# A change to a kernel

A Trainium2 kernel in raw Bass for eight cores. Each change is traced through the code before it is run; then its result is given, and at the end why.

## The inputs

From the reference program:

~~~python
kernel_name = 'mk_rec_standalone_d1_rec_r8_981db7'
_drawn_inputs = setup_inputs
def setup_inputs(seed: int=0):
    np.random.seed(seed)
    _w = jnp.asarray
    def _rec_inputs():
        import jax
        import jax.numpy as jnp
        _rk = jax.random.key(seed)
        r_query = -9.80646e-05 + 1.00041 * jax.random.normal(jax.random.fold_in(_rk, 1), (2048, 128), jnp.float32)
        r_keys = -9.97791e-05 + 0.999858 * jax.random.normal(jax.random.fold_in(_rk, 2), (2048, 200, 128), jnp.float32)
        r_mask = jax.random.randint(jax.random.fold_in(_rk, 3), (2048, 200), 0, 2, jnp.int32)
        return (r_query, r_keys, r_mask)
    r_query, r_keys, r_mask = _rec_inputs()
    def _L0_rec_setup():
        import jax, jax.numpy as jnp
        import numpy as np
        EMBED_DIM = 128
        HIDDEN_DIM = 64
        BATCH = 512
        SEQ_LEN = 200
        NEG_INF = -1000000000.0
        key = jax.random.key(seed)
        ks = jax.random.split(key, 9)
        d, h = (EMBED_DIM, HIDDEN_DIM)
        query = jax.random.normal(ks[0], (BATCH, d), dtype=jnp.float32)
        keys = jax.random.normal(ks[1], (BATCH, SEQ_LEN, d), dtype=jnp.float32)
        mask = jax.random.randint(ks[2], (BATCH, SEQ_LEN), 0, 2, dtype=jnp.int32)
        s1 = 1.0 / np.sqrt(4 * d)
        s2 = 1.0 / np.sqrt(h)
        W1 = jax.random.uniform(ks[3], (4 * d, h), jnp.float32, -s1, s1)
        b1 = jax.random.uniform(ks[4], (h,), jnp.float32, -s1, s1)
        W2 = jax.random.uniform(ks[5], (h, h), jnp.float32, -s2, s2)
        b2 = jax.random.uniform(ks[6], (h,), jnp.float32, -s2, s2)
        W3 = jax.random.uniform(ks[7], (h, 1), jnp.float32, -s2, s2)
        b3 = jax.random.uniform(ks[8], (1,), jnp.float32, -s2, s2)
        return {'query': query, 'keys': keys, 'mask': mask, 'W1': W1, 'b1': b1, 'W2': W2, 'b2': b2, 'W3': W3, 'b3': b3}
    _L0_rec_all = _L0_rec_setup()
    _L0_rec_in = {k: v for k, v in _L0_rec_all.items() if k in ('W1', 'b1', 'W2', 'b2', 'W3', 'b3')}
    del _L0_rec_all
    return {'r_query': r_query, 'r_keys': r_keys, 'r_mask': r_mask, 'L0_rec_W1': _L0_rec_in['W1'], 'L0_rec_b1': _L0_rec_in['b1'], 'L0_rec_W2': _L0_rec_in['W2'], 'L0_rec_b2': _L0_rec_in['b2'], 'L0_rec_W3': _L0_rec_in['W3'], 'L0_rec_b3': _L0_rec_in['b3']}
def setup_inputs(seed=0):
    import zlib
    import numpy as np
    out = dict(_drawn_inputs(seed))
    spreads = {}
    factors = {'L0_rec_b1': 8.0, 'L0_rec_b2': 2.989}
    for name, (base, spread) in spreads.items():
        noise = np.random.default_rng([zlib.crc32(name.encode()), seed]).standard_normal(out[name].shape)
        drawn = base * np.exp(spread * noise) if base else spread * noise
        out[name] = jnp.asarray(drawn.astype(out[name].dtype))
    for name, factor in factors.items():
        out[name] = (out[name] * factor).astype(out[name].dtype)
    return out
~~~

## The kernel

This version passes the check below.

~~~python
from contextlib import ExitStack
import numpy as np
import concourse.bass as bass
import concourse.mybir as mybir
from concourse.alu_op_type import AluOpType as ALU
F32 = mybir.dt.float32
BF16 = mybir.dt.bfloat16
I32 = mybir.dt.int32
ACT = mybir.ActivationFunctionType
AX = mybir.AxisListType
P = 128
NCORES = 8
TAKEN = 3e38
B, S, D, H = 2048 // NCORES, 200, 128, 64
CB = 16
NCH = B // CB
STEP = CB // 2
NSTEP = B // STEP
QT = 2 * S
RING = 6
LARGEST = 3.4e38
MASK_AFTER = 5
LOAD = 4
MASK_PARTS, MASK_BEFORE = (0, 3, 7, NCH), (None, 5, 8)
PIECES = [(0, 0, 4), (0, 4, 8), (0, 8, 12), (0, 12, 16), (1, 0, 8), (1, 8, 16)]
PARTS = 3
EXACT = NCH - 2
QUADS, R4 = 4, 4
QUAD_ORDER = (0, 2, 1, 3)
W1_AT, QT_AT, EARLY = 0, 4 * H, 4 * H + B
W2_AT = EARLY
W3_AT, B1_AT, B2_AT, B3_AT = (W2_AT + H + n for n in range(4))
SEL_AT = B3_AT + 1
NOT0_AT, IS2_AT = SEL_AT + R4, SEL_AT + R4 + 1
PARAMS = IS2_AT + 1
WE_ROWS = 128
WE_START = 96
WE_SINGLE = 16
BLOCK = 8
SLICES = (36, 42, 48, 54, 59, 64)
EXACT_AFTER = 8
BURST = 2
BANKS = 4
JUNK = 4
WARM = 7
OUT_PARTS = 2
SOFTMAX_OPS = [[[0], [], []], [[1], [], []], [[], [], []]]
LAST_OPS = [[[], [], [0]], [[], [1], []]]
def softmax_ops(n):
    return LAST_OPS if n == NCH - 1 else SOFTMAX_OPS
def l3_step(n):
    return min(2 * n + 3, NSTEP)
def broadcast_plan():
    units = [(n, u, q) for n in range(NCH) for u in range(2) for q in QUAD_ORDER]
    plan, place = [], 0
    while sum(map(len, plan)) < len(units):
        done = sum(map(len, plan))
        plan.append([k for k in range(done, min(done + BURST, len(units)))
                     if place >= 2 * l3_step(units[k][0]) + 4])
        place += 1
    return units, plan
UNITS, PLAN = broadcast_plan()
LAST_STEP = (len(PLAN) + 1) // 2
def units_at(t, place):
    return PLAN[2 * t + place] if 0 <= 2 * t + place < len(PLAN) else []
def row_of(k, j):
    _, u, q = UNITS[k]
    return STEP * (q // 2) + 4 * j + 2 * u + q % 2
HELPED = [113, 115, 117, 119, 121]
def summed_through(k):
    return 2 * (k + 1 - sum(x <= k for x in HELPED))
def bank_plan():
    plan, last = {}, {bank: None for bank in range(BANKS)}
    def take(use):
        bank = next(iter(last))
        plan[use] = bank, last.pop(bank)
        last[bank] = use
    for t in range(LAST_STEP):
        for n in range(NCH - 1):
            if t == l3_step(n):
                take(("scores", n))
        for k in units_at(t, 0):
            take(("unit", k))
        if t == NSTEP:
            last = {**{BANKS + x: None for x in range(4)}, **last}
            take(("scores", NCH - 1))
        for k in units_at(t, 1):
            take(("unit", k))
    return plan
BANK = bank_plan()
def build_program():
    nc = bass.Bass("TRN2", target_bir_lowering=False)
    keys = nc.dram_tensor("keys", (NCH, D, CB * S), F32, kind="ExternalInput").ap()
    params = nc.dram_tensor("params", (P, PARAMS), F32, kind="ExternalInput").ap()
    mask = nc.dram_tensor("mask", (QUADS * R4 * PARTS, NCH, S), I32, kind="ExternalInput").ap()
    out = nc.dram_tensor("out", (D, B), F32, kind="ExternalOutput").ap()
    with ExitStack() as ctx:
        def sb(name, shape, dt=F32):
            return ctx.enter_context(nc.sbuf_tensor(name, shape, dt))
        def ps(name):
            return ctx.enter_context(nc.psum_tensor(name, [P, 512], F32))
        def sem(name):
            return ctx.enter_context(nc.semaphore(name))
        ring = sb("ring", [P, RING, CB * S])
        we = sb("we", [P, B, H])
        par = sb("par", [P, PARAMS])
        mask_sb = sb("mask_sb", [P, NCH, S], I32)
        w_key = sb("w_key", [P, H])
        w_query = sb("w_query", [P, H])
        w3_sb = sb("w3_sb", [P, 2, 32])
        warm = sb("warm", [P, 512], BF16)
        sel = sb("sel", [P, 2, R4, H], BF16)
        sel_exact = sb("sel_exact", [P, 2, R4, H])
        taken = sb("taken", [P, 2])
        bias1 = sb("bias1", [P, B // 2])
        h1 = sb("h1", [P, 2, 2, QT])
        h2 = sb("h2", [P, 2, 2, 2, QT])
        lim = sb("lim", [P, 2, S], BF16)
        drop = sb("drop", [P, QUADS, 32], BF16)
        sc = sb("sc", [P, 2, S])
        pr = sb("pr", [P, 2, S])
        norm = sb("norm", [P, S])
        rinv = sb("rinv", [P, 2])
        nmax = sb("nmax", [P, 2])
        rsum = sb("rsum", [P, 2])
        high = sb("high", [P, S], BF16)
        rest = sb("rest", [P, S])
        middle = sb("middle", [P, S], BF16)
        parts = sb("parts", [P, 2, S], BF16)
        spare = [we[:, 8 * x:8 * x + 8, :].rearrange("p r h -> p (r h)")[:, 0:QT] for x in range(2 * len(HELPED))]
        help_prob, help_prod = spare[:len(HELPED)], spare[len(HELPED):]
        junk = sb("junk", [P, JUNK, S])
        out_t = sb("out_t", [P, B])
        w4 = par[:, W1_AT + 3 * H:W1_AT + 4 * H]
        q_t = par[:, QT_AT:QT_AT + B]
        w2 = par[:, W2_AT:W2_AT + H]
        ps_1 = [ps("ps_10"), ps("ps_11")]
        ps_2 = [ps("ps_20"), ps("ps_21")]
        ps_b = [ps(f"ps_b{i}") for i in range(BANKS)] + ps_2 + ps_1
        def l2_bank(t, half):
            return (ps_1 if t == NSTEP - 1 else ps_2)[half]
        early_loaded = sem("early_loaded")
        params_loaded = sem("params_loaded")
        mask_loaded = [sem(f"mask_loaded{i}") for i in range(len(MASK_BEFORE))]
        first_keys = [sem(f"first_keys{i}") for i in range(len(PIECES))]
        keys_loaded = [[sem(f"keys_loaded{i}_{x}") for x in range(CB // LOAD)] for i in range(RING)]
        w1_ready = sem("w1_ready")
        w1_copied = sem("w1_copied")
        qw_done = sem("qw_done")
        bias1_ready = sem("bias1_ready")
        cleared = sem("cleared")
        warm_ready = sem("warm_ready")
        mask_cleared = sem("mask_cleared")
        w3_ready = sem("w3_ready")
        sel_cleared = sem("sel_cleared")
        sel_ready = sem("sel_ready")
        taken_ready = sem("taken_ready")
        limits_ready = sem("limits_ready")
        we_rows = sem("we_rows")
        we_scaled = sem("we_scaled")
        we_slice = sem("we_slice")
        l1_done = sem("l1_done")
        relu1_done = sem("relu1_done")
        l2_done = sem("l2_done")
        relu2_done = sem("relu2_done")
        l3_done = sem("l3_done")
        drop_cleared = sem("drop_cleared")
        drop_ready = sem("drop_ready")
        max_ready = sem("max_ready")
        exp_done = sem("exp_done")
        rinv_ready = sem("rinv_ready")
        split = sem("split")
        parts_ready = sem("parts_ready")
        exact_cleared = sem("exact_cleared")
        sel_exact_ready = sem("sel_exact_ready")
        normalised = [sem(f"normalised{n}") for n in range(EXACT, NCH)]
        bc_done = sem("bc_done")
        rows_summed = sem("rows_summed")
        help_copied = sem("help_copied")
        help_product = sem("help_product")
        help_summed = sem("help_summed")
        stored = sem("stored")
        block = ctx.enter_context(nc.Block())
        @block.sync
        def _(sp):
            def load_mask(part):
                n0, n1 = MASK_PARTS[part:part + 2]
                for q in range(QUADS):
                    sp.dma_start(mask_sb[32 * q:32 * q + R4 * PARTS, n0:n1, :],
                                 mask[q * R4 * PARTS:(q + 1) * R4 * PARTS, n0:n1, :]).then_inc(mask_loaded[part], 16)
            sp.dma_start(par[:, 0:EARLY], params[:, 0:EARLY]).then_inc(early_loaded, 16)
            for i, (n, i0, i1) in enumerate(PIECES):
                sp.dma_start(ring[:, n, i0 * S:i1 * S], keys[n][:, i0 * S:i1 * S]).then_inc(first_keys[i], 16)
                if i == MASK_AFTER:
                    sp.wait_ge(mask_cleared, 1)
                    load_mask(0)
            for n in range(PIECES[-1][0] + 1, NCH):
                if n in MASK_BEFORE:
                    load_mask(MASK_BEFORE.index(n))
                for x in range(CB // LOAD):
                    if n >= RING:
                        sp.wait_ge(rows_summed, CB * (n - RING + 1) + LOAD * x)
                    part = slice(x * LOAD * S, (x + 1) * LOAD * S)
                    sp.dma_start(ring[:, n % RING, part], keys[n][:, part]).then_inc(keys_loaded[n % RING][x], 16)
            for part in range(OUT_PARTS):
                rows = slice(part * B // OUT_PARTS, (part + 1) * B // OUT_PARTS)
                sp.wait_ge(rows_summed, summed_through(rows.stop // 2 - 1))
                if rows.stop == B:
                    sp.wait_ge(help_summed, 2 * len(HELPED))
                sp.dma_start(out[:, rows], out_t[:, rows]).then_inc(stored, 16)
            sp.wait_ge(stored, 16 * OUT_PARTS)
        @block.gpsimd
        def _(pool):
            nc.gpsimd.memset(w3_sb[:, :, :], 0.0).then_inc(cleared, 1)
            nc.gpsimd.memset(sel[:, :, :, :], 0.0).then_inc(sel_cleared, 1)
            nc.gpsimd.memset(drop[:, :, :], 0.0).then_inc(drop_cleared, 1)
            nc.gpsimd.memset(mask_sb[:, :, :], 0).then_inc(mask_cleared, 1)
            pool.wait_ge(params_loaded, 16)
            nc.gpsimd.tensor_scalar(taken[:, 0:1], par[:, B3_AT:B3_AT + 1], TAKEN, 1.0, ALU.add, ALU.mult).then_inc(taken_ready, 1)
            nc.gpsimd.tensor_scalar(taken[:, 1:2], par[:, B3_AT:B3_AT + 1], TAKEN, -1.0, ALU.add, ALU.mult).then_inc(taken_ready, 1)
            def weights(h0, h1):
                for h in range(h0, h1):
                    ins = nc.gpsimd.tensor_scalar(we[:, WE_ROWS:, h], q_t[:, WE_ROWS:], w4[:, h:h + 1], w_key[:, h:h + 1],
                                                  ALU.mult, ALU.add)
                if h1 == H:
                    ins.then_inc(we_slice, 1)
            def split_parts(n):
                b = n % 2
                pool.wait_ge(rinv_ready, n + 1)
                if n >= 1:
                    pool.wait_ge(parts_ready, n)
                nc.gpsimd.tensor_scalar(norm[:, :], pr[:, b, :], rinv[:, b:b + 1], 1.0, ALU.mult, ALU.mult).then_inc(split, 1)
                nc.gpsimd.tensor_scalar(high[:, :], pr[:, b, :], rinv[:, b:b + 1], par[:, NOT0_AT:NOT0_AT + 1],
                                        ALU.mult, ALU.mult).then_inc(split, 1)
                pool.wait_ge(split, 4 * n + 2)
                nc.gpsimd.tensor_tensor(rest[:, :], norm[:, :], high[:, :], ALU.add).then_inc(split, 1)
                pool.wait_ge(split, 4 * n + 3)
                nc.gpsimd.tensor_scalar(middle[:, :], rest[:, :], par[:, IS2_AT:IS2_AT + 1], 1.0,
                                        ALU.mult, ALU.mult).then_inc(split, 1)
                pool.wait_ge(split, 4 * n + 4)
                if n >= 2:
                    pool.wait_ge(bc_done, 2 * QUADS * (n - 1))
                nc.gpsimd.tensor_tensor(parts[:, b, :], rest[:, :], middle[:, :], ALU.add).then_inc(parts_ready, 1)
            def normalise(n):
                pool.wait_ge(rinv_ready, n + 1)
                nc.gpsimd.tensor_scalar(norm[:, :], pr[:, n % 2, :], rinv[:, n % 2:n % 2 + 1], 1.0,
                                        ALU.mult, ALU.mult).then_inc(normalised[n - EXACT], 1)
            def products(k):
                x, n = HELPED.index(k), UNITS[k][0]
                pool.wait_ge(help_copied, x + 1)
                for j in range(2):
                    i = row_of(k, j)
                    nc.gpsimd.tensor_tensor(help_prod[x][:, j * S:(j + 1) * S],
                                            help_prob[x][:, j * S:(j + 1) * S],
                                            ring[:, n % RING, i * S:(i + 1) * S], ALU.mult).then_inc(help_product, 1)
            pool.wait_ge(w1_ready, 2)
            done = 0
            for n in range(NCH):
                upto = SLICES[n] if n < len(SLICES) else H
                if done < upto:
                    weights(done, upto)
                done = upto
                if n < EXACT:
                    split_parts(n)
                if n == EXACT_AFTER - 2:
                    nc.gpsimd.memset(sel_exact[:, :, :, :], 0.0).then_inc(exact_cleared, 1)
            normalise(EXACT)
            for k in HELPED:
                products(k)
        @block.scalar
        def _(act):
            act.dma_start(par[:, EARLY:], params[:, EARLY:]).then_inc(params_loaded, 16)
            act.wait_ge(params_loaded, 16)
            act.wait_ge(cleared, 1)
            for u in range(2):
                for j in range(2):
                    ins = nc.scalar.copy(w3_sb[j * H:(j + 1) * H, u, 2 * u + j:2 * u + j + R4 * (PARTS - 1) + 1:R4],
                                         par[j * H:(j + 1) * H, W3_AT:W3_AT + 1].to_broadcast([H, PARTS]))
            ins.then_inc(w3_ready, 1)
            act.wait_ge(qw_done, 1)
            nc.scalar.activation(bias1[:, :], ps_2[0][:, 0:B // 2], ACT.Identity,
                                 bias=par[:, B1_AT:B1_AT + 1]).then_inc(bias1_ready, 1)
            act.wait_ge(sel_cleared, 1)
            for q in range(QUADS):
                rows = slice(32 * q, 32 * (q + 1))
                ins = nc.scalar.copy(sel[rows, q % 2, :, :],
                                     par[rows, SEL_AT:SEL_AT + R4].unsqueeze(2).to_broadcast([32, R4, H]))
            ins.then_inc(sel_ready, 1)
            act.wait_ge(bias1_ready, 1)
            def relu1(t, j):
                k = 2 * t + j
                act.wait_ge(l1_done, k + 1)
                if t >= 2:
                    act.wait_ge(l2_done, 2 * (t - 1))
                for u in range(2):
                    ins = nc.scalar.activation(h1[:, t % 2, j, u * S:(u + 1) * S], ps_1[k % 2][:, u * S:(u + 1) * S],
                                               ACT.Relu, bias=bias1[:, 2 * k + u:2 * k + u + 1])
                ins.then_inc(relu1_done, 1)
            def relu2(t, half):
                n = t // 2
                act.wait_ge(l2_done, 2 * t + half + 1)
                if n >= 2:
                    act.wait_ge(l3_done, n - 1)
                nc.scalar.activation(h2[:, n % 2, t % 2, half, :], l2_bank(t, half)[:, 0:QT], ACT.Relu,
                                     bias=par[:, B2_AT:B2_AT + 1]).then_inc(relu2_done, 1)
            def exps(n):
                act.wait_ge(max_ready, n + 1)
                if n >= 2:
                    act.wait_ge(parts_ready, n - 1)
                nc.scalar.activation(pr[:, n % 2, 0:S], sc[:, n % 2, :], ACT.Exp, bias=nmax[:, n % 2:n % 2 + 1], scale=-1.0,
                                     accum_out=rsum[:, n % 2:n % 2 + 1]).then_inc(exp_done, 1)
            def drops():
                act.wait_ge(drop_cleared, 1)
                for q in range(QUADS):
                    rows = slice(32 * q, 32 * (q + 1))
                    ins = nc.scalar.mul(drop[rows, q, 0:R4 * PARTS].rearrange("p (x r) -> p x r", x=PARTS),
                                        par[rows, SEL_AT:SEL_AT + R4].unsqueeze(1).to_broadcast([32, PARTS, R4]),
                                        par[rows, IS2_AT:IS2_AT + 1])
                ins.then_inc(drop_ready, 1)
            def limits(n):
                if n == 0:
                    act.wait_ge(taken_ready, 2)
                if n in MASK_PARTS:
                    act.wait_ge(mask_loaded[MASK_PARTS.index(n)], 16 * QUADS)
                if n >= 2:
                    act.wait_ge(l3_done, n - 1)
                nc.scalar.activation(lim[:, n % 2, :], mask_sb[:, n, :], ACT.Relu, scale=taken[:, 1:2],
                                     bias=taken[:, 0:1]).then_inc(limits_ready, 1)
            def normalise(n):
                act.wait_ge(rinv_ready, n + 1)
                act.wait_ge(parts_ready, EXACT)
                nc.scalar.mul(rest[:, :], pr[:, n % 2, :], rinv[:, n % 2:n % 2 + 1]).then_inc(normalised[n - EXACT], 1)
            def help_copy(k):
                x = HELPED.index(k)
                act.wait_ge(bc_done, k + 1)
                nc.scalar.copy(help_prob[x], ps_b[BANK["unit", k][0]][:, 0:2 * S]).then_inc(help_copied, 1)
            def help_sum(k):
                x = HELPED.index(k)
                for j in range(2):
                    act.wait_ge(help_product, 2 * x + j + 1)
                    r = CB * UNITS[k][0] + row_of(k, j)
                    product = help_prod[x][:, j * S:(j + 1) * S]
                    nc.scalar.activation(product, product, ACT.Copy, accum_out=out_t[:, r:r + 1]).then_inc(help_summed, 1)
            for t in range(NSTEP):
                relu1(t, 0)
                if t == 0:
                    drops()
                relu1(t, 1)
                if t == l3_step(0) - 1:
                    limits(0)
                if t >= 1:
                    for n in range(NCH - 1):
                        if t == l3_step(n):
                            limits(n + 1)
                            exps(n)
                    relu2(t - 1, 0)
                    relu2(t - 1, 1)
            relu2(NSTEP - 1, 0)
            relu2(NSTEP - 1, 1)
            help_copy(113)
            exps(NCH - 1)
            normalise(NCH - 1)
            help_copy(115)
            help_sum(113)
            help_copy(117)
            help_sum(115)
            help_copy(119)
            help_sum(117)
            help_copy(121)
            help_sum(119)
            help_sum(121)
        @block.tensor
        def _(pe):
            pe.wait_ge(warm_ready, 1)
            for _ in range(WARM):
                pe.matmul(ps_b[0][:, :], warm[:, 0:P], warm[:, :], start=True, stop=True)
            pe.wait_ge(w1_ready, 2)
            for half in range(2):
                mm = pe.matmul(ps_2[0][half * H:(half + 1) * H, 0:B // 2], w_query[:, :], q_t[:, half:B:2],
                               start=True, stop=True)
            mm.then_inc(qw_done, 1)
            pe.wait_ge(params_loaded, 16)
            def layer1(t, j):
                k, n = 2 * t + j, t // 2
                i0 = 4 * k % CB
                if n <= PIECES[-1][0]:
                    for i, piece in enumerate(PIECES):
                        if piece[:2] == (n, i0):
                            pe.wait_ge(first_keys[i], 16)
                else:
                    pe.wait_ge(keys_loaded[n % RING][i0 // LOAD], 16 * (n // RING + (n % RING > PIECES[-1][0])))
                if 4 * k < WE_SINGLE:
                    pe.wait_ge(we_rows, k + 1)
                elif 4 * k < WE_ROWS and 4 * k % BLOCK == 0:
                    pe.wait_ge(we_rows, k + BLOCK // 4)
                elif 4 * k == WE_ROWS:
                    pe.wait_ge(we_slice, 1)
                if k >= 2:
                    pe.wait_ge(relu1_done, k - 1)
                for u in range(2):
                    for half in range(2):
                        r = 4 * k + 2 * u + half
                        i = r % CB
                        mm = pe.matmul(ps_1[k % 2][half * H:(half + 1) * H, u * S:(u + 1) * S], we[:, r, :],
                                       ring[:, n % RING, i * S:(i + 1) * S], start=True, stop=True)
                mm.then_inc(l1_done, 1)
            def layer2(t):
                pe.wait_ge(relu1_done, 2 * t + 2)
                for half in range(2):
                    if 1 <= t < NSTEP - 1:
                        pe.wait_ge(relu2_done, 2 * (t - 1) + half + 1)
                    for j in range(2):
                        mm = pe.matmul(l2_bank(t, half)[j * H:(j + 1) * H, 0:QT], w2[half * H:(half + 1) * H, :],
                                       h1[half * H:(half + 1) * H, t % 2, j, :], start=True, stop=True)
                    mm.then_inc(l2_done, 1)
            def free_bank(use, number):
                bank, former = BANK[use, number]
                if former and former[0] == "scores":
                    pe.wait_ge(max_ready, former[1] + 1)
                elif former and former[1] in HELPED:
                    pe.wait_ge(help_copied, HELPED.index(former[1]) + 1)
                elif former:
                    pe.wait_ge(rows_summed, summed_through(former[1]))
                elif bank == BANKS - 1:
                    pe.wait_ge(we_rows, WE_ROWS // 4)
                return ps_b[bank]
            def layer3(n):
                pe.wait_ge(relu2_done, 4 * (n + 1))
                if n == 0:
                    pe.wait_ge(w3_ready, 1)
                    pe.wait_ge(drop_ready, 1)
                pe.wait_ge(limits_ready, n + 1)
                bank = free_bank("scores", n)
                for q in range(QUADS):
                    pe.matmul(bank[32 * q:32 * (q + 1), 0:S], drop[:, q, :], lim[:, n % 2, :],
                              start=True, stop=False)
                for u in range(2):
                    for q in range(QUADS):
                        mm = pe.matmul(bank[32 * q:32 * (q + 1), 0:S], w3_sb[:, u, :],
                                       h2[:, n % 2, q // 2, q % 2, u * S:(u + 1) * S], start=False, stop=u == 1)
                mm.then_inc(l3_done, 1)
            def broadcast(units):
                for k in units:
                    if k == 0:
                        pe.wait_ge(sel_ready, 1)
                    n = UNITS[k][0]
                    if k % (2 * QUADS) == 0 and n < EXACT:
                        pe.wait_ge(parts_ready, n + 1)
                    elif k % (2 * QUADS) == 0:
                        pe.wait_ge(normalised[n - EXACT], 1)
                        pe.wait_ge(sel_exact_ready, QUADS)
                    formers = [BANK["unit", x][1] for x in units if x >= k]
                    if not (formers[0] and formers[-1] and formers[0][0] == formers[-1][0] == "unit" and len(formers) > 1
                            and HELPED[0] > formers[-1][1] > formers[0][1]):
                        free_bank("unit", k)
                for j in range(2):
                    for k in units:
                        n, u, q = UNITS[k]
                        pair = slice(64 * (q // 2), 64 * (q // 2 + 1))
                        one, probs = (sel, parts[pair, n % 2, :]) if n < EXACT else (sel_exact, (norm, rest)[n - EXACT][pair, :])
                        for half in range(2):
                            mm = pe.matmul(ps_b[BANK["unit", k][0]][half * H:(half + 1) * H, j * S:(j + 1) * S],
                                           one[pair, q % 2, 2 * u + j, :], probs, start=True, stop=True)
                        if j == 1:
                            mm.then_inc(bc_done, 1)
            for t in range(LAST_STEP):
                if t < NSTEP:
                    layer1(t, 0)
                    layer1(t, 1)
                for n in range(NCH - 1):
                    if t == l3_step(n):
                        layer3(n)
                if t == NSTEP - 1:
                    layer2(t - 1)
                    broadcast(units_at(t, 0))
                    layer2(t)
                    broadcast(units_at(t, 1))
                elif t == NSTEP:
                    broadcast(units_at(t, 0))
                    layer3(NCH - 1)
                    broadcast(units_at(t, 1))
                else:
                    broadcast(units_at(t, 0))
                    if 1 <= t < NSTEP:
                        layer2(t - 1)
                    broadcast(units_at(t, 1))
        @block.vector
        def _(dve):
            nc.vector.memset(warm[:, :], 0.0).then_inc(warm_ready, 1)
            dve.wait_ge(early_loaded, 16)
            w1 = [par[:, W1_AT + n * H:W1_AT + (n + 1) * H] for n in range(4)]
            w_key_ps = ps_b[BANKS - 1][:, 0:H]
            w4_ps = ps_b[BANKS - 1][:, H:2 * H]
            nc.vector.tensor_tensor(w_key_ps, w1[1], w1[2], ALU.subtract).then_inc(w1_copied, 1)
            nc.vector.tensor_copy(w4_ps, w4).then_inc(w1_copied, 1)
            nc.vector.tensor_tensor(w_query[:, :], w1[0], w1[2], ALU.add).then_inc(w1_ready, 1)
            nc.vector.tensor_tensor(w_key[:, :], w1[1], w1[2], ALU.subtract).then_inc(w1_ready, 1)
            dve.wait_ge(w1_copied, 2)
            def weights(k):
                for r in range(4 * k, 4 * k + 4):
                    ins = nc.vector.scalar_tensor_tensor(out=we[:, r, :], in0=w4, scalar=q_t[:, r:r + 1],
                                                         in1=w_key_ps,
                                                         op0=ALU.mult, op1=ALU.add)
                ins.then_inc(we_rows, 1)
            def block(r):
                return we[:, r:r + BLOCK, :]
            def scale(r):
                nc.vector.tensor_tensor(block(r), w4_ps.unsqueeze(1).to_broadcast([P, BLOCK, H]),
                                        q_t[:, r:r + BLOCK].unsqueeze(2).to_broadcast([P, BLOCK, H]),
                                        ALU.mult).then_inc(we_scaled, 1)
            def shift(r):
                dve.wait_ge(we_scaled, (r - WE_SINGLE) // BLOCK + 1)
                nc.vector.tensor_tensor(block(r), block(r), w_key_ps.unsqueeze(1).to_broadcast([P, BLOCK, H]),
                                        ALU.add).then_inc(we_rows, BLOCK // 4)
            def blocks(r0, r1):
                scale(r0)
                for r in range(r0, r1, BLOCK):
                    if r + BLOCK < r1:
                        scale(r + BLOCK)
                    shift(r)
            for k in range(WE_SINGLE // 4):
                weights(k)
            blocks(WE_SINGLE, WE_START)
            later = {6: (WE_START, WE_START + BLOCK), 7: (WE_START + BLOCK, WE_ROWS)}
            def exact_selection(q):
                if q == 0:
                    dve.wait_ge(exact_cleared, 1)
                rows = slice(32 * q, 32 * (q + 1))
                nc.vector.tensor_scalar(sel_exact[rows, q % 2, :, :],
                                        par[rows, SEL_AT:SEL_AT + R4].unsqueeze(2).to_broadcast([32, R4, H]),
                                        par[rows, IS2_AT:IS2_AT + 1], -1.0, ALU.mult, ALU.mult).then_inc(sel_exact_ready, 1)
            def softmax(n, op):
                b = n % 2
                if op == 0:
                    if EXACT_AFTER <= n < EXACT_AFTER + QUADS:
                        exact_selection(n - EXACT_AFTER)
                    dve.wait_ge(l3_done, n + 1)
                    if n >= 2:
                        dve.wait_ge(exp_done, n - 1)
                    nc.vector.tensor_scalar(sc[:, b, :], ps_b[BANK["scores", n][0]][:, 0:S], -1.0, LARGEST, ALU.mult, ALU.min,
                                            accum_out=nmax[:, b:b + 1]).then_inc(max_ready, 1)
                else:
                    dve.wait_ge(exp_done, n + 1)
                    nc.vector.reciprocal(rinv[:, b:b + 1], rsum[:, b:b + 1]).then_inc(rinv_ready, 1)
            def sum_rows(k):
                n = UNITS[k][0]
                bank = ps_b[BANK["unit", k][0]]
                dve.wait_ge(bc_done, k + 1)
                for j in range(2):
                    m = summed_through(k) - 2 + j
                    i = row_of(k, j)
                    if m >= JUNK:
                        dve.wait_ge(rows_summed, m - JUNK + 1)
                    nc.vector.scalar_tensor_tensor(
                        out=junk[:, m % JUNK, :], in0=ring[:, n % RING, i * S:(i + 1) * S],
                        scalar=1.0, in1=bank[:, j * S:(j + 1) * S], op0=ALU.mult, op1=ALU.mult,
                        accum_out=out_t[:, CB * n + i:CB * n + i + 1]).then_inc(rows_summed, 1)
            def softmax_at(place, x):
                for n in range(NCH):
                    since = place - 2 * l3_step(n)
                    for op in softmax_ops(n)[since][x] if 0 <= since < len(softmax_ops(n)) else []:
                        softmax(n, op)
            for t in range(LAST_STEP):
                for place in range(2):
                    ks = units_at(t, place)
                    for x in range(BURST + 1):
                        softmax_at(2 * t + place, x)
                        if x < len(ks) and ks[x] not in HELPED:
                            sum_rows(ks[x])
                    if 2 * t + place in later:
                        blocks(*later[2 * t + place])
    return nc
def kernel(r_query, r_keys, r_mask, L0_rec_W1, L0_rec_b1, L0_rec_W2, L0_rec_b2, L0_rec_W3, L0_rec_b3):
    from concourse.bass_utils import run_bass_kernel_spmd
    query, keys, mask = (np.asarray(a) for a in (r_query, r_keys, r_mask))
    w1, b1, w2, b2, w3, b3 = (np.asarray(a) for a in (L0_rec_W1, L0_rec_b1, L0_rec_W2, L0_rec_b2, L0_rec_W3, L0_rec_b3))
    place = np.arange(P) % 32
    sel = ((place[:, None] % R4 == np.arange(R4)) & (place[:, None] < R4 * PARTS)).astype(np.float32)
    not0 = np.where(place >= R4, -1.0, 0.0).astype(np.float32)[:, None]
    is2 = np.where(place >= 2 * R4, -1.0, 0.0).astype(np.float32)[:, None]
    w1_cols = w1.reshape(4, D, H).transpose(1, 0, 2).reshape(D, 4 * H)
    twice = [np.concatenate([a, a], axis=0) for a in (w2, w3.reshape(H, 1), b1.reshape(H, 1), b2.reshape(H, 1))]
    b3_col = np.repeat(b3.reshape(1, 1), P, axis=0)
    in_maps = []
    for core in range(NCORES):
        rows = slice(core * B, (core + 1) * B)
        keys_t = np.ascontiguousarray(keys[rows].reshape(NCH, CB, S, D).transpose(0, 3, 1, 2)).reshape(NCH, D, CB * S)
        params = np.concatenate([w1_cols, query[rows].T, *twice, b3_col, sel, not0, is2], axis=1)
        m = mask[rows].reshape(NCH, 2, 2, 2, 2, S).transpose(1, 4, 3, 2, 0, 5).reshape(QUADS, 1, R4, NCH, S)
        m = np.concatenate([m] * PARTS, axis=1).reshape(QUADS * PARTS * R4, NCH, S)
        in_maps.append({"keys": keys_t, "params": np.ascontiguousarray(params),
                        "mask": np.ascontiguousarray(m)})
    nc = build_program()
    res = run_bass_kernel_spmd(nc, in_maps, core_ids=list(range(NCORES)))
    return np.concatenate([res.results[core]["out"].T for core in range(NCORES)], axis=0)
~~~

## The check

Each version is built for the chip and then run in the instruction-level simulator with its race detector on. The run must end, and the outputs must be finite and agree with the reference within bounds. A version can fail by a data race, a semaphore race, a deadlock, NaN or inf, wrong values, a read of memory that it has not written, or a refusal by the build. The simulator fills memory that was never written with NaN and refuses most reads of bytes that still belong to an earlier tile.

## Change 1, to the kernel above

~~~diff
--- before.py
+++ after.py
@@ -44,48 +44,56 @@
 JUNK = 4
 WARM = 7
 OUT_PARTS = 2
-SOFTMAX_OPS = [[[0], [], []], [[1], [], []], [[], [], []]]
-LAST_OPS = [[[], [], [0]], [[], [1], []]]
+POOL_LIMITS = 8
+SOFTMAX_OPS = [[[0], [1], []]]
+LAST_OPS = {NCH - 2: [[[0], [], [1]]], NCH - 1: [[[0], [], [1]]]}
 def softmax_ops(n):
-    return LAST_OPS if n == NCH - 1 else SOFTMAX_OPS
-def l3_step(n):
-    return min(2 * n + 3, NSTEP)
+    return LAST_OPS.get(n, SOFTMAX_OPS)
+def l3_place(n):
+    return {NCH - 2: 61, NCH - 1: 65}.get(n, 4 * (n + 1) + 3)
+def first_place(n):
+    return 4 * (n + 2) + 2 if n < EXACT else 0
 def broadcast_plan():
     units = [(n, u, q) for n in range(NCH) for u in range(2) for q in QUAD_ORDER]
     plan, place = [], 0
     while sum(map(len, plan)) < len(units):
         done = sum(map(len, plan))
         plan.append([k for k in range(done, min(done + BURST, len(units)))
-                     if place >= 2 * l3_step(units[k][0]) + 4])
+                     if place >= first_place(units[k][0])])
         place += 1
     return units, plan
 UNITS, PLAN = broadcast_plan()
-LAST_STEP = (len(PLAN) + 1) // 2
-def units_at(t, place):
-    return PLAN[2 * t + place] if 0 <= 2 * t + place < len(PLAN) else []
+LAST_PLACE = len(PLAN)
+def units_at(place):
+    return PLAN[place] if place < len(PLAN) else []
 def row_of(k, j):
     _, u, q = UNITS[k]
     return STEP * (q // 2) + 4 * j + 2 * u + q % 2
-HELPED = [113, 115, 117, 119, 121]
+HELPED = [105, 108, 111, 114, 117, 120, 122]
 def summed_through(k):
     return 2 * (k + 1 - sum(x <= k for x in HELPED))
 def bank_plan():
-    plan, last = {}, {bank: None for bank in range(BANKS)}
-    def take(use):
+    plan, layers, units = {}, {BANKS + x: None for x in (2, 3, 1, 0)}, {bank: None for bank in range(BANKS)}
+    def take(last, use):
         bank = next(iter(last))
         plan[use] = bank, last.pop(bank)
         last[bank] = use
-    for t in range(LAST_STEP):
-        for n in range(NCH - 1):
-            if t == l3_step(n):
-                take(("scores", n))
-        for k in units_at(t, 0):
-            take(("unit", k))
-        if t == NSTEP:
-            last = {**{BANKS + x: None for x in range(4)}, **last}
-            take(("scores", NCH - 1))
-        for k in units_at(t, 1):
-            take(("unit", k))
+    for place in range(LAST_PLACE):
+        c, x = divmod(place, 4)
+        if x == 0 and c < NCH:
+            for k in range(4 * c, 4 * c + 4):
+                take(layers, ("layer1", k))
+        for n in range(NCH):
+            if place == l3_place(n):
+                take(layers, ("scores", n))
+        if place == 4 * NCH:
+            units = {**layers, **units}
+            layers = units
+        for k in units_at(place):
+            take(units, ("unit", k))
+        if x < 2 and c < NCH:
+            for half in range(2):
+                take(layers, ("layer2", 4 * c + 2 * x + half))
     return plan
 BANK = bank_plan()
 def build_program():
@@ -137,8 +145,8 @@
         ps_1 = [ps("ps_10"), ps("ps_11")]
         ps_2 = [ps("ps_20"), ps("ps_21")]
         ps_b = [ps(f"ps_b{i}") for i in range(BANKS)] + ps_2 + ps_1
-        def l2_bank(t, half):
-            return (ps_1 if t == NSTEP - 1 else ps_2)[half]
+        def bank_of(use, number):
+            return ps_b[BANK[use, number][0]]
         early_loaded = sem("early_loaded")
         params_loaded = sem("params_loaded")
         mask_loaded = [sem(f"mask_loaded{i}") for i in range(len(MASK_BEFORE))]
@@ -156,6 +164,7 @@
         sel_ready = sem("sel_ready")
         taken_ready = sem("taken_ready")
         limits_ready = sem("limits_ready")
+        pool_limits = sem("pool_limits")
         we_rows = sem("we_rows")
         we_scaled = sem("we_scaled")
         we_slice = sem("we_slice")
@@ -241,6 +250,12 @@
                 if n >= 2:
                     pool.wait_ge(bc_done, 2 * QUADS * (n - 1))
                 nc.gpsimd.tensor_tensor(parts[:, b, :], rest[:, :], middle[:, :], ALU.add).then_inc(parts_ready, 1)
+            def limits(n):
+                if n == POOL_LIMITS:
+                    pool.wait_ge(mask_loaded[-1], 16 * QUADS)
+                pool.wait_ge(l3_done, n - 1)
+                nc.gpsimd.tensor_scalar(lim[:, n % 2, :], mask_sb[:, n, :], 0, taken[:, 0:1],
+                                        ALU.is_equal, ALU.mult).then_inc(pool_limits, 1)
             def normalise(n):
                 pool.wait_ge(rinv_ready, n + 1)
                 nc.gpsimd.tensor_scalar(norm[:, :], pr[:, n % 2, :], rinv[:, n % 2:n % 2 + 1], 1.0,
@@ -262,10 +277,13 @@
                 done = upto
                 if n < EXACT:
                     split_parts(n)
+                if POOL_LIMITS <= n + 2 < NCH:
+                    limits(n + 2)
                 if n == EXACT_AFTER - 2:
                     nc.gpsimd.memset(sel_exact[:, :, :, :], 0.0).then_inc(exact_cleared, 1)
+            products(105)
             normalise(EXACT)
-            for k in HELPED:
+            for k in HELPED[1:]:
                 products(k)
         @block.scalar
         def _(act):
@@ -293,7 +311,7 @@
                 if t >= 2:
                     act.wait_ge(l2_done, 2 * (t - 1))
                 for u in range(2):
-                    ins = nc.scalar.activation(h1[:, t % 2, j, u * S:(u + 1) * S], ps_1[k % 2][:, u * S:(u + 1) * S],
+                    ins = nc.scalar.activation(h1[:, t % 2, j, u * S:(u + 1) * S], bank_of("layer1", k)[:, u * S:(u + 1) * S],
                                                ACT.Relu, bias=bias1[:, 2 * k + u:2 * k + u + 1])
                 ins.then_inc(relu1_done, 1)
             def relu2(t, half):
@@ -301,7 +319,7 @@
                 act.wait_ge(l2_done, 2 * t + half + 1)
                 if n >= 2:
                     act.wait_ge(l3_done, n - 1)
-                nc.scalar.activation(h2[:, n % 2, t % 2, half, :], l2_bank(t, half)[:, 0:QT], ACT.Relu,
+                nc.scalar.activation(h2[:, n % 2, t % 2, half, :], bank_of("layer2", 2 * t + half)[:, 0:QT], ACT.Relu,
                                      bias=par[:, B2_AT:B2_AT + 1]).then_inc(relu2_done, 1)
             def exps(n):
                 act.wait_ge(max_ready, n + 1)
@@ -341,34 +359,36 @@
                     r = CB * UNITS[k][0] + row_of(k, j)
                     product = help_prod[x][:, j * S:(j + 1) * S]
                     nc.scalar.activation(product, product, ACT.Copy, accum_out=out_t[:, r:r + 1]).then_inc(help_summed, 1)
-            for t in range(NSTEP):
-                relu1(t, 0)
-                if t == 0:
-                    drops()
-                relu1(t, 1)
-                if t == l3_step(0) - 1:
-                    limits(0)
-                if t >= 1:
-                    for n in range(NCH - 1):
-                        if t == l3_step(n):
-                            limits(n + 1)
-                            exps(n)
-                    relu2(t - 1, 0)
-                    relu2(t - 1, 1)
-            relu2(NSTEP - 1, 0)
-            relu2(NSTEP - 1, 1)
-            help_copy(113)
+            for c in range(NCH):
+                if c >= 2:
+                    exps(c - 2)
+                for g in range(4):
+                    relu1(2 * c + g // 2, g % 2)
+                    if c == g == 0:
+                        drops()
+                    if g == 1 and 1 <= c <= POOL_LIMITS:
+                        limits(c - 1)
+                for t in (2 * c, 2 * c + 1):
+                    for half in range(2):
+                        relu2(t, half)
+                    if t == 2 * NCH - 2:
+                        exps(NCH - 2)
+            help_copy(105)
+            help_sum(105)
+            help_copy(108)
             exps(NCH - 1)
             normalise(NCH - 1)
-            help_copy(115)
-            help_sum(113)
+            help_copy(111)
+            help_sum(108)
+            help_copy(114)
+            help_sum(111)
             help_copy(117)
-            help_sum(115)
-            help_copy(119)
+            help_sum(114)
+            help_copy(120)
             help_sum(117)
-            help_copy(121)
-            help_sum(119)
-            help_sum(121)
+            help_copy(122)
+            help_sum(120)
+            help_sum(122)
         @block.tensor
         def _(pe):
             pe.wait_ge(warm_ready, 1)
@@ -395,41 +415,48 @@
                     pe.wait_ge(we_rows, k + BLOCK // 4)
                 elif 4 * k == WE_ROWS:
                     pe.wait_ge(we_slice, 1)
-                if k >= 2:
-                    pe.wait_ge(relu1_done, k - 1)
+                bank = free_bank("layer1", k)
                 for u in range(2):
                     for half in range(2):
                         r = 4 * k + 2 * u + half
                         i = r % CB
-                        mm = pe.matmul(ps_1[k % 2][half * H:(half + 1) * H, u * S:(u + 1) * S], we[:, r, :],
+                        mm = pe.matmul(bank[half * H:(half + 1) * H, u * S:(u + 1) * S], we[:, r, :],
                                        ring[:, n % RING, i * S:(i + 1) * S], start=True, stop=True)
                 mm.then_inc(l1_done, 1)
             def layer2(t):
                 pe.wait_ge(relu1_done, 2 * t + 2)
                 for half in range(2):
-                    if 1 <= t < NSTEP - 1:
-                        pe.wait_ge(relu2_done, 2 * (t - 1) + half + 1)
+                    bank = free_bank("layer2", 2 * t + half)
                     for j in range(2):
-                        mm = pe.matmul(l2_bank(t, half)[j * H:(j + 1) * H, 0:QT], w2[half * H:(half + 1) * H, :],
+                        mm = pe.matmul(bank[j * H:(j + 1) * H, 0:QT], w2[half * H:(half + 1) * H, :],
                                        h1[half * H:(half + 1) * H, t % 2, j, :], start=True, stop=True)
                     mm.then_inc(l2_done, 1)
             def free_bank(use, number):
                 bank, former = BANK[use, number]
                 if former and former[0] == "scores":
                     pe.wait_ge(max_ready, former[1] + 1)
+                elif former and former[0] == "layer1":
+                    pe.wait_ge(relu1_done, former[1] + 1)
+                elif former and former[0] == "layer2":
+                    pe.wait_ge(relu2_done, former[1] + 1)
                 elif former and former[1] in HELPED:
                     pe.wait_ge(help_copied, HELPED.index(former[1]) + 1)
                 elif former:
                     pe.wait_ge(rows_summed, summed_through(former[1]))
                 elif bank == BANKS - 1:
                     pe.wait_ge(we_rows, WE_ROWS // 4)
+                elif bank == BANKS:
+                    pe.wait_ge(bias1_ready, 1)
                 return ps_b[bank]
             def layer3(n):
                 pe.wait_ge(relu2_done, 4 * (n + 1))
                 if n == 0:
                     pe.wait_ge(w3_ready, 1)
                     pe.wait_ge(drop_ready, 1)
-                pe.wait_ge(limits_ready, n + 1)
+                if n < POOL_LIMITS:
+                    pe.wait_ge(limits_ready, n + 1)
+                else:
+                    pe.wait_ge(pool_limits, n - POOL_LIMITS + 1)
                 bank = free_bank("scores", n)
                 for q in range(QUADS):
                     pe.matmul(bank[32 * q:32 * (q + 1), 0:S], drop[:, q, :], lim[:, n % 2, :],
@@ -463,27 +490,17 @@
                                            one[pair, q % 2, 2 * u + j, :], probs, start=True, stop=True)
                         if j == 1:
                             mm.then_inc(bc_done, 1)
-            for t in range(LAST_STEP):
-                if t < NSTEP:
-                    layer1(t, 0)
-                    layer1(t, 1)
-                for n in range(NCH - 1):
-                    if t == l3_step(n):
+            for place in range(LAST_PLACE):
+                c, x = divmod(place, 4)
+                if x == 0 and c < NCH:
+                    for g in range(4):
+                        layer1(2 * c + g // 2, g % 2)
+                for n in range(NCH):
+                    if place == l3_place(n):
                         layer3(n)
-                if t == NSTEP - 1:
-                    layer2(t - 1)
-                    broadcast(units_at(t, 0))
-                    layer2(t)
-                    broadcast(units_at(t, 1))
-                elif t == NSTEP:
-                    broadcast(units_at(t, 0))
-                    layer3(NCH - 1)
-                    broadcast(units_at(t, 1))
-                else:
-                    broadcast(units_at(t, 0))
-                    if 1 <= t < NSTEP:
-                        layer2(t - 1)
-                    broadcast(units_at(t, 1))
+                broadcast(units_at(place))
+                if x < 2 and c < NCH:
+                    layer2(2 * c + x)
         @block.vector
         def _(dve):
             nc.vector.memset(warm[:, :], 0.0).then_inc(warm_ready, 1)
@@ -521,7 +538,7 @@
             for k in range(WE_SINGLE // 4):
                 weights(k)
             blocks(WE_SINGLE, WE_START)
-            later = {6: (WE_START, WE_START + BLOCK), 7: (WE_START + BLOCK, WE_ROWS)}
+            later = {8: (WE_START, WE_START + BLOCK), 9: (WE_START + BLOCK, WE_ROWS)}
             def exact_selection(q):
                 if q == 0:
                     dve.wait_ge(exact_cleared, 1)
@@ -537,7 +554,7 @@
                     dve.wait_ge(l3_done, n + 1)
                     if n >= 2:
                         dve.wait_ge(exp_done, n - 1)
-                    nc.vector.tensor_scalar(sc[:, b, :], ps_b[BANK["scores", n][0]][:, 0:S], -1.0, LARGEST, ALU.mult, ALU.min,
+                    nc.vector.tensor_scalar(sc[:, b, :], bank_of("scores", n)[:, 0:S], -1.0, LARGEST, ALU.mult, ALU.min,
                                             accum_out=nmax[:, b:b + 1]).then_inc(max_ready, 1)
                 else:
                     dve.wait_ge(exp_done, n + 1)
@@ -557,18 +574,17 @@
                         accum_out=out_t[:, CB * n + i:CB * n + i + 1]).then_inc(rows_summed, 1)
             def softmax_at(place, x):
                 for n in range(NCH):
-                    since = place - 2 * l3_step(n)
+                    since = place - l3_place(n)
                     for op in softmax_ops(n)[since][x] if 0 <= since < len(softmax_ops(n)) else []:
                         softmax(n, op)
-            for t in range(LAST_STEP):
-                for place in range(2):
-                    ks = units_at(t, place)
-                    for x in range(BURST + 1):
-                        softmax_at(2 * t + place, x)
-                        if x < len(ks) and ks[x] not in HELPED:
-                            sum_rows(ks[x])
-                    if 2 * t + place in later:
-                        blocks(*later[2 * t + place])
+            for place in range(LAST_PLACE):
+                ks = units_at(place)
+                for x in range(BURST + 1):
+                    softmax_at(place, x)
+                    if x < len(ks) and ks[x] not in HELPED:
+                        sum_rows(ks[x])
+                if place in later:
+                    blocks(*later[place])
     return nc
 def kernel(r_query, r_keys, r_mask, L0_rec_W1, L0_rec_b1, L0_rec_W2, L0_rec_b2, L0_rec_W3, L0_rec_b3):
     from concourse.bass_utils import run_bass_kernel_spmd
~~~

### Trace

1. The hunks, in order.
 - Constants: `SOFTMAX_OPS`, `LAST_OPS`, `l3_place`, `first_place`, a new `HELPED` (7 units), `POOL_LIMITS = 8`.
 - `bank_plan`: layer1, layer2 and scores rotate over banks 4..7; units over 0..3; merged at place 64.
 - `bank_of` replaces `l2_bank`; new semaphore `pool_limits`.
 - Pool: `limits(n)` for n 8..15 writes `lim`; `products(105)` moves ahead of `normalise(EXACT)`.
 - ACT: loop by chunk, with exps, limits and help order changed.
 - PE: `free_bank` guards layer1 and layer2; loop by place.
 - DVE: loop by place, `later` at places 8 and 9.

2. Places. `l3_place` gives 7, 11, ..., 59 for n = 0..13, then 61 and 65. `first_place(0)` = 10 with two units per place: chunk 0 takes 10..13, chunk 13 takes 62..65, chunk 14 66..69, chunk 15 70..73. `LAST_PLACE` = 74, so every softmax place is visited. No leftover use of `l3_step` or `LAST_STEP` remains in the changed code.

3. Layer banks. `layers` starts 6, 7, 5, 4 (ps_10, ps_11, ps_21, ps_20). Place 0: layer1 0..3 take 6, 7, 5, 4; layer2 0..3 take the same in places 0 and 1. Scores 0 takes 6 at place 7; layer1 8..11 then take 7, 5, 4, 6. The plan's order inside a place (layer1, scores, units, layer2) equals PE's issue order. Does ps_20 collide with the query product? Layer1 3 has no former user, and `elif bank == BANKS: pe.wait_ge(bias1_ready, 1)` waits for ACT's read of it.

4. Are former readers counted properly? relu1 increments in order of k and relu2 in order 2t+half, so `former[1] + 1` is the right count in both. Scores are read only by DVE's op 0, which increments `max_ready`. Bank 3 first goes to unit 3 at place 11 and waits for `we_rows` 32; DVE finishes those rows at places 8 and 9, needing nothing from PE place 11. No PSUM conflict is left here.

5. First trips, for deadlock. Layer3(0) at place 7 needs `relu2_done` 4 and `limits_ready` 1; ACT's `limits(0)` runs at c = 1, g = 1. DVE place 7 runs op 0, then op 1 waits for `exp_done` 1, which `exps(0)` gives at the start of c = 2, before any relu1 of chunk 2. Layer1 11 reuses bank 6 and waits `max_ready` 1, already issued. Pool's `split_parts(0)` follows, and PE place 10 waits `parts_ready` 1. No cycle.

6. Middle trip, general c. ACT `exps(c-2)` needs layer3(c-2) at place 4c-1 and `split_parts(c-4)`, whose `bc_done` 8(c-5) is met at place 4c-11. Layer1 of chunk c reuses three layer2 banks of chunk c-1 and the scores bank of c-2. Relu2 of chunk c-1 waits layer3(c-3), place 4c-5. Keys of chunk c need at most `rows_summed` 16(c-5)+12, reached at DVE place 4c-7. All precede place 4c.

7. The h1 and h2 buffers. relu1(t) waits `l2_done` 2(t-1), that is layer2(t-2) finished, which PE issues a chunk earlier. relu2 waits `l3_done` n-1. Unchanged waits still cover the double buffers.

8. Pool limits. `limits(8)` runs after `split_parts(6)`, with `mask_loaded[-1]` at 64 and `l3_done` 7; lim[0] was last read by layer3(6), so 7 is exact. Layer3(8) waits `pool_limits` 1. lim[0]'s earlier ACT writer, `limits(6)`, reaches Pool through `limits_ready`, PE and `l3_done`. The last, `limits(15)`, follows `split_parts(13)` and needs `l3_done` 14; layer3(15) waits `pool_limits` 8. ACT covers 0..7 with `1 <= c <= POOL_LIMITS`. No chunk is missed or written twice.

9. Pool reading its own `taken` and memset `mask_sb`: does anything order them, as the Trainium skill says Pool program order does not order different cores? ACT waits `taken_ready` 2 before `limits(0)`, and that reaches Pool through `exp_done` and `rinv_ready`; the memset reaches it through `mask_cleared` and `mask_loaded`.

10. Values and legality. `(mask == 0) * taken` gives 3e38 + b3 or 0, what Relu(-taken·mask + taken) gave. All operands are SBUF, output bf16 and finite; mask values 0 and 1 are exact in fp32. A comparison with an integer literal 0 on Pool is a form not used elsewhere in this kernel; the Trainium skill does not forbid it. A small build risk remains.

11. Merge at place 64. Layer uses so far: 143, so the order is 4, 6, 7, 5, with formers layer2 61, scores 14, layer2 62, layer2 63; then 0..3. Unit 108 takes 4, 109 takes 6, scores 15 takes 7, 110 takes 5, 111 takes 0 (unit 104), 112 takes 1 (105, helped), 113 takes 2, 114 takes 3, 115 takes 4 (108, helped), 117 takes 7 (scores 15), 119 takes 0 (111, helped), 122 takes 3 (114), 125 takes 7 (117). The wait-skipping condition in `broadcast` needs both formers to be units below 105, so none of these is skipped.

12. Tail on ACT: relu2(30), `exps(14)`, relu2(31). `exps(14)` needs layer3(14), which PE issues at place 61 before layer2(31); its bank's former is layer1 62, already through relu1. Layer2 63's former is layer2 60, and relu2(30, 0) comes before `exps(14)`. No cycle. Then copy 105 (`bc_done` 106, place 62), its sum, copy 108 (`bc_done` 109, place 64), and `exps(15)` after layer3(15) at place 65. None of these needs place 66.

13. Does `products(105)` ahead of `normalise(14)` block? It needs only `help_copied` 1. PE place 66 then waits `normalised[0]`, and bank 1 waits `help_copied` 1. Later, copy 114 needs place 67, where bank 4 waits `help_copied` 2; copy 120 needs place 70, where earlier bank 0 needs `help_copied` 3; copy 122 needs bank 3 with `help_copied` 4. ACT supplies each earlier. Pool's product order equals ACT's sum order, so the `help_product` counts fit.

14. Spare space: 14 slots of 8 rows use we rows 0..111, whose last layer1 reader is k = 27, long before `bc_done` 106. The final output waits `rows_summed` 2·(128−7) = 242 and `help_summed` 14; the first half waits 128. Ring slots of chunks 13..15 are not reloaded.

15. `rinv`, `pr` and `rest` reuse: op 1 of n waits exps(n), which waits `parts_ready` n-1, so split_parts(n-2) has read both. ACT's `rest` write waits `parts_ready` 14. `sel_exact` is cleared after `limits(8)` and DVE waits for that clear at place 39; no dependence back.

16. Weighing. No fault followed through. The riskiest new access is Pool's write of `lim`, closed by `pool.wait_ge(l3_done, n - 1)` and PE's `pool_limits` wait. The forecast is a pass, with slight doubt over the new Pool comparison.

Verdict before the run: it passes the check (chance of passing: 86 in 100).

### Result

The version passed the check.

## Why change 1 passed

A near version deadlocked:

~~~text
DeadlockException: Deadlock detected!
simulate(): machine quiescent with 5 timeline(s) still parked — deadlock:
  Core 0: DVE waits for PE, PE waits for DVE.
  Core 0: DVE is stuck at I-2550 (EventSemaphore, just before kernel.py:571): bc_done (Sem167) is 2 and must be >= 3. PE I-1180 (Matmult, kernel.py:489) would add 1, but comes 6 instructions after I-1174, where PE is stuck; 125 more instructions would add to it.
  Core 0: PE is stuck at I-1174 (EventSemaphore, just before kernel.py:489): we_rows (Sem148) is 24 and must be >= 32. DVE I-2564 (TensorTensor, kernel.py:530) would add 2, but comes 14 instructions after I-2550, where DVE is stuck; 3 more instructions would add to it.
[cut]
~~~

From that version to this one:

~~~diff
--- before.py
+++ after.py
@@ -539,5 +539,5 @@
                 weights(k)
             blocks(WE_SINGLE, WE_START)
-            later = {11: (WE_START, WE_START + BLOCK), 12: (WE_START + BLOCK, WE_ROWS)}
+            later = {8: (WE_START, WE_START + BLOCK), 9: (WE_START + BLOCK, WE_ROWS)}
             def exact_selection(q):
                 if q == 0:
~~~

What the near version got wrong was the moment DVE builds the last weight rows, 96 to 127. Their operands `w_key_ps` and `w4_ps` lie in bank 3. Unit 3 is the first use of that bank, at place 11, and `free_bank` there makes PE run `pe.wait_ge(we_rows, WE_ROWS // 4)`, a wait for 32.

`broadcast` runs the waits of both its units before any matmul of either, so unit 2's product cannot go out ahead of that wait. DVE runs `blocks(*later[place])` after the place's `sum_rows`. The near version put the two builds at places 11 and 12. There DVE waited in `sum_rows(2)` for `bc_done` 3, while PE waited for `we_rows` 32 with 24 counted (96 / 4). The message prints exactly these two waits. The missing 8 are four `shift` increments of 2: I-2564 and the three more it counts.

`later = {8: (WE_START, WE_START + BLOCK), 9: (WE_START + BLOCK, WE_ROWS)}` puts both builds ahead of the first units, at place 10, so 32 is reached without PE's place 11. The kernel before the change used places 6 and 7, also ahead of its first units at place 10. The rule comes from the code and the message.

The trace in hindsight. Step 4 decided it: bank 3 waits for `we_rows` 32, and DVE reaches that at places 8 and 9, "needing nothing from PE place 11". The near run shows the alternative. Step 6 is false in one number: `rows_summed` 16(c-5)+12 is not "reached at DVE place 4c-7". Chunk c-5 starts at place 4c-10 and adds 4 rows a place, so the twelfth comes at 4c-8; the conclusion stands. Step 16 ranked Pool's `lim` write as riskiest, while the near run failed at `later`. The pass settles step 10's doubt about the Pool comparison for this build and simulator; a chip was not run.

To carry over. When one engine's work list is re-timed by place, check that the increments another engine awaits before a place's first broadcast matmul are issued ahead of the first wait on that broadcast's results. Here that meant finishing the `we_rows` builds before `sum_rows(2)`.
